# A change to a kernel

A Trainium2 kernel in raw Bass. Each change is traced through the code before it is run; then its result is given, and at the end why.

## The inputs

The reference program's inputs, by name, type and shape:

~~~text
x: float32 [8, 128, 512]
ctx_4096: float32 [8, 128, 512]
mask_1x1xSxS2_ff0: float32 [1, 1, 128, 128]
L0_xattn_Wq: float32 [512, 512]
L0_xattn_Wk: float32 [512, 128]
L0_xattn_Wv: float32 [512, 128]
L0_xattn_Wo: float32 [512, 512]
L0_ffn_W_base: float32 [512, 512]
L0_ffn_b_base: float32 [512]
L0_ffn_W_router: float32 [8, 512]
L0_ffn_A_stack: float32 [8, 16, 512]
L0_ffn_B_stack: float32 [8, 512, 16]
L1_xattn_Wq: float32 [512, 512]
L1_xattn_bq: float32 [512]
L1_xattn_Wk: float32 [512, 512]
L1_xattn_bk: float32 [512]
L1_xattn_Wv: float32 [512, 512]
L1_xattn_bv: float32 [512]
L1_xattn_interference: float32 [16, 4, 4]
L1_xattn_amp: float32 [1]
L1_xattn_Wo: float32 [512, 512]
L1_xattn_bo: float32 [512]
L1_ffn_W_base: float32 [512, 512]
L1_ffn_b_base: float32 [512]
L1_ffn_W_router: float32 [8, 512]
L1_ffn_b_router: float32 [8]
L1_ffn_lora_A: float32 [8, 512, 16]
L1_ffn_lora_B: float32 [8, 16, 512]
L2_ffn_w1: int32 [5504, 64]
L2_ffn_s1: float32 [11008]
L2_ffn_w2: int32 [5504, 64]
L2_ffn_s2: float32 [11008]
L2_ffn_w3: int32 [5504, 64]
L2_ffn_s3: float32 [11008]
L3_xattn_q_proj_w: float32 [4096, 512]
L3_xattn_k_proj_w: float32 [1024, 512]
L3_xattn_v_proj_w: float32 [1024, 512]
L3_xattn_o_proj_w: float32 [512, 4096]
L3_xattn_q_norm_w: float32 [128]
L3_xattn_k_norm_w: float32 [128]
L3_ffn_route_w: float32 [8, 512]
L3_ffn_A: float32 [8, 16, 512]
L3_ffn_Bw: float32 [8, 512, 16]
~~~

## The kernel

This version passes the check below. Parts that the changes do not touch are left out, as marked.

~~~python
from contextlib import ExitStack
import numpy as np
import concourse.bass as bass
from concourse import mybir
from concourse.alu_op_type import AluOpType as ALU
ACT = mybir.ActivationFunctionType
AX = mybir.AxisListType
F32 = mybir.dt.float32
F32R = mybir.dt.float32r
F16 = mybir.dt.float16
BF16 = mybir.dt.bfloat16
I32 = mybir.dt.int32
U32 = mybir.dt.uint32
P = 128
B = 8
D = 512
KC = D // P
TOK = B * P
HALF = TOK // 2
HB = B // 2
EPS = 1e-5
# ... lines 22 to 28 left out
def split_passes(nc, out, stationary, moving, first, last):
    for n, (s, m) in enumerate(PASSES):
        ins = nc.tensor.matmul(out, stationary[s], moving[m], start=first and n == 0, stop=last and n == 2)
    return ins
def fp(ap):
    return ap.bitcast(F32)
def load_inputs(nc, c, d):
    with ExitStack() as ctx:
        raw = ctx.enter_context(nc.sbuf_tensor("ctx_raw", [P, KC, TOK], F32))
        loaded = c.sem("in_loaded")
        ctx_loaded = c.sem("ctx_loaded")
        high = c.sem("ctx_high")
# ... lines 41 to 70 left out
    n.stats_done, n.mv_done, n.var_ready = c.sem(t + "stats_done"), c.sem(t + "mv_done"), c.sem(t + "var_ready")
# ... lines 72 to 92 left out
def norm_transpose(nc, c, d, t, xnT, bias=None):
# ... lines 94 to 161 left out
def small_head_attention(nc, c, d, layer, xnT):
# ... lines 163 to 168 left out
    SCALE = (8 if own_kv else 16) ** -0.5
    N = B * SG
    t = f"a{layer}_"
    with ExitStack() as ctx:
        def sb(name, shape, dt=F32):
            return ctx.enter_context(nc.sbuf_tensor(t + name, shape, dt))
        def pair(name, shape, dt=F32R):
            return sb(name + "_hi", shape, dt), sb(name + "_lo", shape, dt)
        def sem(name):
            return c.sem(t + name)
        kTm = pair("kTm", [P, MASKS, TOK])
        qT = pair("qT", [P, 4 if own_kv else 1, TOK])
        wq, wk, wv, wo = pair("wq", [P, KC, P]), pair("wk", [P, KC, P]), pair("wv", [P, KC, P]), pair("wo", [P, D])
# ... lines 182 to 195 left out
        prob = sb("prob", [P, 2, HALF])
        pT = pair("pT", [P, 2, HALF], F16)
        o_raw, o_inv, o_sb = sb("o_raw", [P, 2, P]), sb("o_inv", [P, 2, HEADS]), sb("o_sb", [P, 2, P])
        oT = pair("oT", [P, 2, P])
        once_loaded = sem("once_loaded")
# ... lines 201 to 208 left out
        m_full = sem("m_full")
        m_high = sem("m_high")
        m_free = sem("m_free")
# ... lines 212 to 215 left out
        s_free = sem("s_free")
        p_ready = sem("p_ready")
# ... lines 218 to 223 left out
        S, PT, OB, M = c.bank[0:2], c.bank[2:4], c.bank[4:6], c.bank[6:8]
# ... lines 225 to 227 left out
        order = (["fq", "fk", "fv", "fb"] if own_kv else []) + ["q0", "q1"] + (["k0", "k1", "v0", "v1"] if own_kv else [])
# ... lines 229 to 231 left out
        by_act = [x for x in order if x[0] != "o" and x != "fb"]
        assert len(ahead) % 2 == 0 and len(order) % 2 == 0
        def tile(g, name):
            return ahead.index(name) if name in ahead else g * len(order) + (len(ahead) + order.index(name))
        def high(g, name):
            return ahead.index(name) if name in ahead else g * len(by_act) + (len(ahead) + by_act.index(name))
        def bank_of(name):
            return M[(ahead.index(name) if name in ahead else order.index(name)) % 2]
# ... lines 240 to 270 left out
            def split(raw, parts, highs, done):
                one = c.ones[:, 0:1].broadcast_to([P, raw.shape[1]]) if raw.ndim == 2 else \
                    c.ones[:, 0:1].unsqueeze(2).broadcast_to([P, raw.shape[1], raw.shape[2]])
                nc.gpsimd.tensor_tensor(parts[0], raw, one, ALU.mult).then_inc(split_high, 1)
                pool.wait_ge(split_high, highs + 1)
                nc.gpsimd.tensor_tensor(parts[1], raw, fp(parts[0]), ALU.subtract).then_inc(done, 1)
# ... lines 277 to 315 left out
            def take(g, name):
                pe.wait_ge(m_free, tile(g, name) + 1)
                return bank_of(name)
            def transposed(g, name, w, rhs, half):
                bank = take(g, name)
                for k in range(KC):
                    ins = split_passes(nc, bank[:, :], [x[:, k, :] for x in w],
                                       [x[:, k, half * HALF:(half + 1) * HALF] for x in rhs], k == 0, k == KC - 1)
                ins.then_inc(m_full, 1)
# ... lines 325 to 478 left out
        def _(dve):
# ... lines 480 to 492 left out
            def values(g, half):
                dve.wait_ge(m_high, high(g, f"v{half}") + 1)
                for u in range(HB):
# ... lines 496 to 498 left out
                    if own_kv:
                        src = src.rearrange("p (h e m) -> p h m e", h=4, m=4)
                        first = first.rearrange("p (h m) e -> p h m e", h=4)
# ... lines 502 to 505 left out
                    ins = nc.vector.tensor_tensor(out, src, first, ALU.subtract)
# ... lines 507 to 520 left out
            with dve.Fori(0, KC) as g:
# ... lines 522 to 540 left out
                else:
                    for half in range(2):
                        dve.wait_ge(m_high, high(g, f"q{half}") + 1)
                        cols = slice(half * HALF, (half + 1) * HALF)
                        nc.vector.tensor_tensor(qT[1][:, 0, cols], bank_of(f"q{half}")[:, :], fp(qT[0][:, 0, cols]),
                                                ALU.subtract).then_inc(m_free, 1)
                for n in range(N + 5):
# ... lines 548 to 558 left out
                    if ends(n - 2) is not None:
# ... lines 560 to 562 left out
                        sums = OB[r][:, 0:HEADS * VW].rearrange("p (h w) -> p h w", w=VW)
# ... lines 564 to 567 left out
                        if own_kv:
                            out = o_sb[:, r, :].rearrange("p (h e m) -> p h m e", h=4, m=4)
                            raw = o_raw[:, r, :].rearrange("p (h m e) -> p h m e", h=4, m=4)
                            inv = o_inv[:, r, :].rearrange("p (h m) -> p h m", h=4).unsqueeze(3).broadcast_to([P, 4, 4, DV])
                        else:
                            out = o_sb[:, r, :].rearrange("p (h e) -> p h e", h=HEADS)
                            raw = o_raw[:, r, :].rearrange("p (h e) -> p h e", h=HEADS)
                            inv = o_inv[:, r, :].unsqueeze(2).broadcast_to([P, HEADS, DV])
# ... lines 576 to 588 left out
class Chain:
    def __init__(self, eng, sem, base):
        self.eng, self.sem, self.base, self.n = eng, sem, base, 0
    def __call__(self, ins):
        ins.then_inc(self.sem, 1)
        self.n += 1
        self.eng.wait_ge(self.sem, self.base + self.n)
def moe_ffn(nc, c, d, layer):
    W = HB
    base = layer != 3
# ... lines 599 to 601 left out
    with ExitStack() as ctx:
        def sb(name, shape, dt=F32):
            return ctx.enter_context(nc.sbuf_tensor(t + name, shape, dt))
        def pair(name, shape, dt=F32R):
            return sb(name + "_hi", shape, dt), sb(name + "_lo", shape, dt)
        def sem(name):
            return c.sem(t + name)
        n = layernorm_steps(nc, c, t, ctx, W)
        xnT = pair("xnT", [P, W, KC, P])
# ... lines 611 to 613 left out
        if base:
            w0_raw, w0 = sb("w0_raw", [P, KC, D]), pair("w0", [P, KC, D])
# ... lines 616 to 620 left out
        index, index_f = sb("index", [P, W, EXPERTS], U32), sb("index_f", [P, W, EXPERTS])
# ... lines 622 to 633 left out
        gap_ready, exp_ready = sem("gap_ready"), sem("exp_ready")
# ... lines 635 to 702 left out
        def _(dve):
# ... lines 704 to 713 left out
            with dve.Fori(0, B // W) as it:
# ... lines 715 to 720 left out
                for u in range(W):
                    dve.wait_ge(h_full, it * W + (u + 1))
                    if layer == 1:
                        ins = nc.vector.tensor_tensor(logits[:, u, :], c.bank[u][:, LR:NA], router_bias[:, :], ALU.add)
# ... lines 725 to 762 left out
                for u in range(W):
                    ins = nc.vector.tensor_tensor(hs[:, u, :].rearrange("p (e r) -> p e r", e=EXPERTS),
# ... lines 765 to 777 left out
def context_attention(nc, c, d):
    W = HB
    t = "a2_"
    with ExitStack() as ctx:
        def sb(name, shape, dt=F32):
            return ctx.enter_context(nc.sbuf_tensor(t + name, shape, dt))
        def pair(name, shape, dt=F32R):
            return sb(name + "_hi", shape, dt), sb(name + "_lo", shape, dt)
        def sem(name):
            return c.sem(t + name)
        n = layernorm_steps(nc, c, t, ctx, W)
        xnT = pair("xnT", [P, W, KC, P])
        raw = sb("raw", [P, W, D])
        cx = pair("cx", [P, W, D])
        minus_max, sums, inv = sb("minus_max", [P, W]), sb("sums", [P, W]), sb("inv", [P, W])
        prob = sb("prob", [P, W, P])
# ... lines 794 to 796 left out
        s_full, max_ready, p_ready, inv_ready = sem("s_full"), sem("max_ready"), sem("p_ready"), sem("inv_ready")
# ... lines 798 to 851 left out
        def _(dve):
            dve.sem_inc(added, W)
            with dve.Fori(0, B // W) as it:
# ... lines 855 to 872 left out
                for u in range(W):
                    dve.wait_ge(out_full, it * W + (u + 1))
                    xb = c.x[:, bass.ds(it * W + u, 1), :].rearrange("p a n -> p (a n)")
                    nc.vector.scalar_tensor_tensor(xb, c.bank[u][:, :], inv[:, u:u + 1], xb, ALU.mult, ALU.add).then_inc(added, 1)
def gated_ffn(nc, c, d, xnT):
    t = "f2_"
    with ExitStack() as ctx:
        def sb(name, shape, dt=F32):
            return ctx.enter_context(nc.sbuf_tensor(t + name, shape, dt))
        def pair(name, shape, dt=F32R):
            return sb(name + "_hi", shape, dt), sb(name + "_lo", shape, dt)
        def sem(name):
            return c.sem(t + name)
# ... lines 886 to 926 left out
        def _(pool):
            def scale(ch):
                pool.wait_ge(scales_loaded, ch * 96 + 96)
                for w in range(3):
                    pool.wait_ge(as_float, ch * 3 + (w + 1))
                    nc.gpsimd.tensor_tensor(weight[:, w, :], weight[:, w, :], scales[:, w, :], ALU.mult).then_inc(weight_ready, 1)
            def low(ch):
                for w in range(3):
# ... lines 935 to 938 left out
                    nc.gpsimd.tensor_tensor(parts[w][1][:, :], weight[:, w, :], fp(parts[w][0][:, :]),
                                            ALU.subtract).then_inc(w_low if w < 2 else w2_low, 1)
# ... lines 941 to 944 left out
        def _(pe):
            def chunk(ch):
                pe.wait_ge(w_low, ch * 2 + 2)
                for half in range(2):
                    pe.wait_ge(hidden_ready, ch * 2 + (half + 1))
                    for w in range(2):
                        for k in range(KC):
                            ins = split_passes(nc, UP[2 * half + w][:, :], [x[:, k * P:(k + 1) * P] for x in parts[w]],
                                               [x[:, k, half * HALF:(half + 1) * HALF] for x in xnT], k == 0, k == KC - 1)
                        ins.then_inc(up_full, 1)
                pe.wait_ge(w2_low, ch + 1)
                for b in range(B):
                    if b % HB == 0:
                        pe.wait_ge(h_low, ch * 2 + (b // HB + 1))
                    pe.wait_ge(added, ch * B + (b + 1))
                    split_passes(nc, OUT[b % 4][:, :], [x[:, b * P:(b + 1) * P] for x in hT], [x[:, :] for x in parts[2]],
                                 True, True).then_inc(out_full, 1)
            with pe.Fori(0, HCH) as ch:
                chunk(ch)
        @block.scalar
        def _(act):
            def high(ch, w):
                act.wait_ge(weight_ready, ch * 3 + (w + 1))
                nc.scalar.copy(parts[w][0][:, :], weight[:, w, :]).then_inc(w_high if w < 2 else w2_high, 1)
            def to_float(ch):
                for w in range(3):
                    act.wait_ge(unpacked, ch * 3 + (w + 1))
                    nc.scalar.copy(weight[:, w, :], packed[:, w, :]).then_inc(as_float, 1)
            def chunk(ch, more):
                if more:
# ... lines 975 to 977 left out
                for half in range(2):
# ... lines 979 to 981 left out
                    nc.scalar.copy(hT[0][:, half * HALF:(half + 1) * HALF], hidden[:, half, :]).then_inc(h_high, 1)
                if more:
                    act.wait_ge(up_full, ch * 4 + 4)
                    high(ch + 1, 0)
                    high(ch + 1, 1)
                    act.wait_ge(out_full, ch * B + B)
                    high(ch + 1, 2)
            to_float(0)
            high(0, 0)
            high(0, 1)
            high(0, 2)
            with act.Fori(0, LAST) as ch:
# ... lines 994 to 996 left out
        def _(dve):
            def unpack(ch):
                dve.wait_ge(packed_loaded, ch * 16 + 16)
                for w in range(3):
                    by = shifts[:, 0:1].broadcast_to([P, D]) if w < 2 else shifts[:, 1:1 + D]
# ... lines 1002 to 1005 left out
            def chunk(ch, more):
                if more:
                    unpack(ch + 1)
                for half in range(2):
                    dve.wait_ge(up_full, ch * 4 + (2 * half + 2))
                    dve.wait_ge(gate_ready, ch * 2 + (half + 1))
                    nc.vector.tensor_tensor(hidden[:, half, :], UP[2 * half + 1][:, :], gate[:, half, :], ALU.mult).then_inc(hidden_ready, 1)
                    dve.wait_ge(h_high, ch * 2 + (half + 1))
                    cols = slice(half * HALF, (half + 1) * HALF)
                    nc.vector.tensor_tensor(hT[1][:, cols], hidden[:, half, :], fp(hT[0][:, cols]), ALU.subtract).then_inc(h_low, 1)
                for b in range(B):
                    dve.wait_ge(out_full, ch * B + (b + 1))
                    nc.vector.tensor_tensor(c.x[:, b, :], OUT[b % 4][:, :], c.x[:, b, :], ALU.add).then_inc(added, 1)
            dve.sem_inc(hidden_ready, 2)
            dve.sem_inc(added, 4)
            dve.wait_ge(shifts_loaded, 16)
            unpack(0)
# ... lines 1023 to 1034 stand in the diff
        def pair(name, shape, dt=F32R):
            return sb(name + "_hi", shape, dt), sb(name + "_lo", shape, dt)
# ... lines 1037 to 1051 stand in the diff
        minus_max, sums, inv = sb("minus_max", [P, 3, H]), sb("sums", [P, 3, H]), sb("inv", [P, 3, H])
        prob = sb("prob", [P, 3, H, P])
        pT = pair("pT", [P, HALF])
        oT = pair("oT", [P, H, P])
        once_loaded = sem("once_loaded")
# ... lines 1057 to 1068 stand in the diff
        max_ready, exp_ready, inv_ready = sem("max_ready"), sem("exp_ready"), sem("inv_ready")
# ... lines 1070 to 1090 stand in the diff
            sp.dma_start(norms[:, :], d["L3_norms"]).then_inc(once_loaded, 16)
            sp.dma_start(mask[:, :], d["mask"]).then_inc(once_loaded, 16)
            def load(g, name, width):
                sp.dma_start(raw[:, 0:width], d[name][bass.ds(g, 1)].rearrange("a p n -> (a p) n")).then_inc(raw_loaded, 16)
            load(0, "L3_wkv", 2 * D)
            sp.wait_ge(raw_split, 1)
            load(0, "L3_wq", 4 * D)
            sp.wait_ge(raw_split, 2)
            load(0, "L3_wo", 4 * D)
            with sp.Fori(1, G) as g:
                sp.wait_ge(raw_split, g * 3)
                load(g, "L3_wkv", 2 * D)
                sp.wait_ge(raw_split, g * 3 + 1)
                load(g, "L3_wq", 4 * D)
                sp.wait_ge(raw_split, g * 3 + 2)
# ... lines 1106 to 1196 stand in the diff
                        ins.then_inc(s_full, 1)
                    if 0 <= n - 4 < N:
# ... lines 1199 to 1208 stand in the diff
                        pe.wait_ge(pT_low, g * N + (b + 1))
                        split_passes(nc, OB[b % 2][:, :], [x[:, b, :] for x in v], [x[:, :] for x in pT], True, True).then_inc(o_full, 1)
                    if 0 <= n - 2 < N:
                        b = n - 2
                        pe.wait_ge(p_ready, g * N + (b + 1))
# ... lines 1214 to 1245 stand in the diff
                            ins = nc.scalar.activation(prob[:, n % 3, h, :], prob[:, n % 3, h, :], ACT.Exp,
                                                       bias=minus_max[:, n % 3, h:h + 1], accum_out=sums[:, n % 3, h:h + 1])
                        ins.then_inc(exp_ready, 1)
                    if 0 <= n - 2 < N:
                        b = n - 2
                        act.wait_ge(pT_full, g * N + (b + 1))
                        nc.scalar.copy(pT[0][:, :], PT[b % 2][:, :]).then_inc(pT_high, 1)
                    if 0 <= n - 3 < N:
# ... lines 1254 to 1324 stand in the diff
                        nc.vector.tensor_tensor(pT[1][:, :], PT[b % 2][:, :], fp(pT[0][:, :]), ALU.subtract).then_inc(pT_low, 1)
                    if 0 <= n - 3 < N:
                        b = n - 3
                        dve.wait_ge(o_high, g * N + (b + 1))
                        nc.vector.tensor_tensor(oT[1][:, :, :], OB[b % 2][:, :].rearrange("p (h t) -> p h t", h=H),
# ... lines 1330 to 1337 stand in the diff
        in_use = []
        def new_semaphore(name):
            in_use.append(nc.alloc_semaphore(name))
            return in_use[-1]
        def clear_semaphores():
            nc.clear_and_free_semaphores(in_use)
            in_use.clear()
            nc.all_engine_barrier()
        c.sem = new_semaphore
        c.x = ctx.enter_context(nc.sbuf_tensor("x", [P, B, D], F32))
        c.ctxT = [ctx.enter_context(nc.sbuf_tensor(f"ctxT_{n}", [P, KC, TOK], F32R)) for n in ("hi", "lo")]
        c.consts = ctx.enter_context(nc.sbuf_tensor("consts_sb", [P, CONSTS], F32))
        c.ones = ctx.enter_context(nc.sbuf_tensor("ones", [P, P], F32))
        c.scratch = ctx.enter_context(nc.sbuf_tensor("scratch", [P, 1], F32))
        c.minus_half = ctx.enter_context(nc.sbuf_tensor("minus_half", [P, 40], F32))
        c.ident = c.consts[:, IDENT:IDENT + P]
        c.bank = [ctx.enter_context(nc.psum_tensor(f"bank{n}", [P, HALF], F32)) for n in range(8)]
        load_inputs(nc, c, d)
        def with_xnT(t, body, bias=None):
            with ExitStack() as inner:
                xnT = [inner.enter_context(nc.sbuf_tensor(f"{t}_{n}", [P, KC, TOK], F32R)) for n in ("xnT_hi", "xnT_lo")]
                norm_transpose(nc, c, d, t + "_", xnT, bias)
                body(xnT)
        steps = [
            lambda: with_xnT("n0", lambda xnT: small_head_attention(nc, c, d, 0, xnT)),
            lambda: moe_ffn(nc, c, d, 0),
            lambda: with_xnT("n1", lambda xnT: small_head_attention(nc, c, d, 1, xnT), "L1_bo"),
            lambda: moe_ffn(nc, c, d, 1),
            lambda: context_attention(nc, c, d),
            lambda: with_xnT("n2", lambda xnT: gated_ffn(nc, c, d, xnT)),
            lambda: with_xnT("n3", lambda xnT: wide_head_attention(nc, c, d, xnT)),
            lambda: moe_ffn(nc, c, d, 3),
        ]
        for n, step in enumerate(steps):
# ... lines 1372 to 1375 left out
def layouts(a):
# ... lines 1377 to 1381 left out
    o["ctxT"] = rows(ctx.transpose(2, 0, 1).reshape(D, TOK))
# ... lines 1383 to 1391 left out
    inter = np.broadcast_to(f["L1_xattn_interference"].reshape(KC, 4, 1, 4, 4), (KC, 4, 8, 4, 4))
    o["L1_inter"] = inter.reshape(KC, P, 4).transpose(1, 0, 2)
    o["L1_amp"] = np.broadcast_to(f["L1_xattn_amp"].reshape(1, 1), (P, 1))
# ... lines 1395 to 1423 left out
    wq = f["L3_xattn_q_proj_w"].reshape(8, 4 * P, KC, P).transpose(0, 3, 2, 1)
    o["L3_wq"] = wq.reshape(8, P, 4 * D)
    wkv = [f[f"L3_xattn_{n}_proj_w"].reshape(8, P, KC, P).transpose(0, 3, 2, 1).reshape(8, P, D) for n in "kv"]
# ... lines 1427 to 1440 left out
~~~

## The check

Each version is built for the chip and then run in the instruction-level simulator with its race detector on. The run must end, and the outputs must be finite and agree with the reference within bounds. A version can fail by a data race, a semaphore race, a deadlock, NaN or inf, wrong values, a read of memory that it has not written, or a refusal by the build. The simulator fills memory that was never written with NaN and refuses most reads of bytes that still belong to an earlier tile.

## Change 1, to the kernel above

~~~diff
--- before.py
+++ after.py
@@ -1023,12 +1023,45 @@
             with dve.Fori(0, LAST) as ch:
                 chunk(ch, True)
             chunk(LAST, False)
+class Place:
+    def __init__(self, base, names):
+        self.base, self.names = base, names
+    def __call__(self, name):
+        return self.base + self.names.index(name)
 def wide_head_attention(nc, c, d, xnT):
     G, H = 8, 4
     t = "a3_"
-    SCALE = P ** -0.5
     N = B
-    LAGS = 5
+    TICKS = N + 5
+    LATE = {0: ["q10"], 1: ["q11"], 2: ["q12", "s10"], 3: ["q13", "s11"]}
+    EARLY = {8: ["k0", "k1"], 9: ["sk0", "v0", "sk1", "v1"], 10: ["q00", "w0", "q01"],
+             11: ["r0", "q02", "s00"], 12: ["r1", "q03", "w1", "s01"]}
+    early = [x for n in sorted(EARLY) for x in EARLY[n]]
+    body = []
+    for n in range(TICKS):
+        body += [f"o{n - 4}"] if 0 <= n - 4 < N else []
+        body += LATE.get(n, []) + EARLY.get(n, [])
+    assert len(early) % 2 == 0 and len(body) % 2 == 0
+    def by_act(names):
+        return [x for x in names if x[0] in "kqw"]
+    def squares(names):
+        return [x for x in names if x[0] in "kq"]
+    class Where:
+        def __init__(self, g, last=False):
+            first = g is None
+            names = early if first else body
+            if last:
+                names = [x for x in body if x not in early]
+            def base(f):
+                return 0 if first else g * len(f(body)) + len(f(early))
+            self.tile = Place(base(list), names)
+            self.high = Place(base(by_act), by_act(names))
+            self.names = names
+        def bank(self, name):
+            return M[self.names.index(name) % 2]
+        def ring(self, name):
+            return squares(self.names).index(name) % 2
+    M = c.bank[6:8]
     with ExitStack() as ctx:
         def sb(name, shape, dt=F32):
             return ctx.enter_context(nc.sbuf_tensor(t + name, shape, dt))
@@ -1037,15 +1070,15 @@
         def sem(name):
             return c.sem(t + name)
         raw = sb("raw", [P, 4 * D])
-        wq, wo = pair("wq", [P, KC, H * P]), pair("wo", [P, H, D])
-        wkv = pair("wkv", [P, 2 * KC, P])
+        wq, wo = pair("wq", [P, KC * H * P]), pair("wo", [P, H * D])
+        wkv = pair("wkv", [P, 2 * KC * P])
         norms = sb("norms", [P, 2])
         mask = sb("mask", [P, P])
         square = sb("square", [P, 2, HALF])
         qT = pair("qT", [P, H, TOK])
         kT = pair("kT", [P, TOK])
         v = pair("v", [P, B, P])
-        held = sb("held", [P, TOK])
+        held_k, held_v = sb("held_k", [P, TOK]), sb("held_v", [P, TOK])
         diag = sb("diag", [P, HB, P])
         var_q, rq = sb("var_q", [P, B, H]), sb("rq", [P, B, H])
         var_k, rk = sb("var_k", [P, B]), sb("rk", [P, B])
@@ -1057,12 +1090,11 @@
         raw_loaded = sem("raw_loaded")
         raw_high = sem("raw_high")
         raw_split = sem("raw_split")
-        m_full, m_high = sem("m_full"), sem("m_high")
+        m_full = sem("m_full")
+        m_high = sem("m_high")
         m_free = sem("m_free")
-        ss_done = sem("ss_done")
-        var_ready = sem("var_ready")
-        rms_ready = sem("rms_ready")
-        rq_ready, diag_ready = sem("rq_ready"), sem("diag_ready")
+        rk_ready, rq_ready = sem("rk_ready"), sem("rq_ready")
+        diag_ready = sem("diag_ready")
         k_high, k_low = sem("k_high"), sem("k_low")
         s_full = sem("s_full")
         s_free = sem("s_free")
@@ -1070,21 +1102,7 @@
         p_ready = sem("p_ready")
         pT_full, pT_high, pT_low = sem("pT_full"), sem("pT_high"), sem("pT_low")
         o_full, o_high, o_low = sem("o_full"), sem("o_high"), sem("o_low")
-        S, PT, OB, M = c.bank[0:2], c.bank[2:4], c.bank[4:6], c.bank[6:8]
-        order = ["v0", "v1", "w0", "w1", "k0", "k1"] + [f"q{h}{a}" for h in range(2) for a in range(H)] + ["r0", "r1"]
-        order += [f"o{b}" for b in range(B)]
-        by_act = [x for x in order if x[0] in "wkq"]
-        squares = [x for x in order if x[0] in "kq"]
-        USES = 2 + N
-        assert len(order) % 2 == 0 and len(squares) % 2 == 0
-        def tile(g, name):
-            return g * len(order) + order.index(name)
-        def high(g, name):
-            return g * len(by_act) + by_act.index(name)
-        def squared(g, name):
-            return g * len(squares) + squares.index(name)
-        def bank_of(name):
-            return M[order.index(name) % 2]
+        S, PT, OB = c.bank[0:2], c.bank[2:4], c.bank[4:6]
         block = ctx.enter_context(nc.Block())
         @block.sync
         def _(sp):
@@ -1106,91 +1124,110 @@
                 load(g, "L3_wo", 4 * D)
         @block.gpsimd
         def _(pool):
-            def split(g, n, w, width):
-                pool.wait_ge(raw_loaded, g * 48 + (n * 16 + 16))
-                nc.gpsimd.tensor_tensor(w[0], raw[:, 0:width], c.ones[:, 0:1].broadcast_to([P, width]), ALU.mult).then_inc(raw_high, 1)
-                pool.wait_ge(raw_high, g * 3 + (n + 1))
-                nc.gpsimd.tensor_tensor(w[1], raw[:, 0:width], fp(w[0]), ALU.subtract).then_inc(raw_split, 1)
-            def flat(w):
-                return [x[:, :, :].rearrange("p a n -> p (a n)") for x in w]
-            def split_kv_q(g):
-                split(g, 0, flat(wkv), 2 * D)
-                split(g, 1, flat(wq), 4 * D)
-            def group(g):
-                split(g, 2, flat(wo), 4 * D)
-                pool.wait_ge(var_ready, g * 2 + 1)
-                nc.gpsimd.tensor_tensor(rk[:, :], var_k[:, :], c.minus_half[:, 0:B], ALU.pow).then_inc(rms_ready, 1)
-                pool.wait_ge(var_ready, g * 2 + 2)
-                nc.gpsimd.tensor_tensor(rq[:, :, :].rearrange("p b h -> p (b h)"), var_q[:, :, :].rearrange("p b h -> p (b h)"),
-                                        c.minus_half[:, 0:B * H], ALU.pow).then_inc(rms_ready, 1)
-                for b in range(B):
-                    pool.wait_ge(inv_ready, g * N + (b + 1))
-                    pool.wait_ge(exp_ready, g * N + (b + 1))
-                    nc.gpsimd.tensor_tensor(prob[:, b % 3, :, :], prob[:, b % 3, :, :],
-                                            inv[:, b % 3, :].unsqueeze(2).broadcast_to([P, H, P]), ALU.mult).then_inc(p_ready, 1)
-            split_kv_q(0)
-            group(0)
-            with pool.Fori(1, G) as g:
-                pool.wait_ge(m_free, tile(g - 1, f"o{B - 1}") + 3)
-                split_kv_q(g)
-                group(g)
+            def split(g, slab, piece):
+                w, first, pieces = ((wkv, 0, 2), (wq, 2, 4), (wo, 6, 4))[slab]
+                cols = slice(piece * D, (piece + 1) * D)
+                if piece == 0:
+                    pool.wait_ge(raw_loaded, g * 48 + (slab * 16 + 16))
+                nc.gpsimd.tensor_tensor(w[0][:, cols], raw[:, cols], c.ones[:, 0:1].broadcast_to([P, D]), ALU.mult).then_inc(raw_high, 1)
+                pool.wait_ge(raw_high, g * 10 + (first + piece + 1))
+                ins = nc.gpsimd.tensor_tensor(w[1][:, cols], raw[:, cols], fp(w[0][:, cols]), ALU.subtract)
+                if piece == pieces - 1:
+                    ins.then_inc(raw_split, 1)
+            def factors(g, w, name):
+                if name[:2] == "sk":
+                    half = int(name[2])
+                    cols = slice(half * HB, (half + 1) * HB)
+                    pool.wait_ge(m_free, w.tile(name) + 3)
+                    nc.gpsimd.tensor_tensor(rk[:, cols], var_k[:, cols], c.minus_half[:, 0:HB], ALU.pow).then_inc(rk_ready, 1)
+                elif name[0] == "s":
+                    half, j = int(name[1]), int(name[2])
+                    part = slice(half * HB, (half + 1) * HB), slice(2 * j, 2 * j + 2)
+                    pool.wait_ge(m_free, w.tile(name) + 3)
+                    nc.gpsimd.tensor_tensor(rq[:, part[0], part[1]], var_q[:, part[0], part[1]],
+                                            c.minus_half[:, 0:2 * HB].rearrange("p (b a) -> p b a", b=HB), ALU.pow).then_inc(rq_ready, 1)
+            def attention(g, w, more):
+                work = {0: [(2, 0), (2, 1)], 1: [(2, 2)], 2: [(2, 3)]}
+                if more:
+                    work |= {5: [(0, 0), (0, 1)], 6: [(1, 0)], 7: [(1, 1)], 8: [(1, 2)], 9: [(1, 3)]}
+                for n in range(TICKS):
+                    if 0 <= n - 1 < N:
+                        b = n - 1
+                        pool.wait_ge(inv_ready, g * N + (b + 1))
+                        nc.gpsimd.tensor_tensor(prob[:, b % 3, :, :], prob[:, b % 3, :, :],
+                                                inv[:, b % 3, :].unsqueeze(2).broadcast_to([P, H, P]), ALU.mult).then_inc(p_ready, 1)
+                    for name in LATE.get(n, []):
+                        factors(g, w, name)
+                    for slab, piece in work.get(n, []):
+                        if (slab, piece) == (2, 0):
+                            pool.wait_ge(m_free, w.tile.base + 2)
+                        if (slab, piece) == (1, 0):
+                            pool.wait_ge(m_free, w.tile("q13") + 3)
+                        split(g if slab == 2 else g + 1, slab, piece)
+                    if more:
+                        for name in EARLY.get(n, []):
+                            factors(g + 1, w, name)
+            for piece in range(2):
+                split(0, 0, piece)
+            for piece in range(4):
+                split(0, 1, piece)
+            for name in early:
+                factors(0, Where(None), name)
+            with pool.Fori(0, G - 1) as g:
+                attention(g, Where(g), True)
+            attention(G - 1, Where(G - 1, True), False)
         @block.tensor
         def _(pe):
-            def take(g, name):
-                pe.wait_ge(m_free, tile(g, name) + 1)
-                return bank_of(name)
-            def transposed(g, name, w, rhs, half):
-                bank = take(g, name)
+            def project(w, name, weights, rhs, half):
+                bank = w.bank(name)
                 for k in range(KC):
-                    ins = split_passes(nc, bank[:, :], [x[k] for x in w], [x[:, k, half * HALF:(half + 1) * HALF] for x in rhs],
+                    ins = split_passes(nc, bank[:, :], [x[k] for x in weights], [x[:, k, half * HALF:(half + 1) * HALF] for x in rhs],
                                        k == 0, k == KC - 1)
                 ins.then_inc(m_full, 1)
-            def sums_of_squares(g, name):
-                half = int(name[1])
-                pe.wait_ge(m_high, high(g, name) + 1)
-                for u in range(HB):
-                    b = half * HB + u
-                    out = S[0][:, b:b + 1] if name[0] == "k" else S[1][:, b * H + int(name[2]):b * H + int(name[2]) + 1]
-                    ins = nc.tensor.matmul(out, square[:, squares.index(name) % 2, u * P:(u + 1) * P], c.ones[:, 0:1],
-                                           start=True, stop=True)
-                ins.then_inc(ss_done, 1)
-            pe.wait_ge(once_loaded, 32)
-            with pe.Fori(0, G) as g:
-                pe.wait_ge(raw_split, g * 3 + 1)
-                for half in range(2):
-                    transposed(g, f"v{half}", [[x[:, KC + k, :] for k in range(KC)] for x in wkv], c.ctxT, half)
-                for half in range(2):
-                    bank = take(g, f"w{half}")
-                    pe.wait_ge(m_free, tile(g, f"v{half}") + 3)
+            def tile(g, w, name):
+                pe.wait_ge(m_free, w.tile(name) + 1)
+                bank = w.bank(name)
+                kind, half = name[0], int(name[-1] if name[:2] == "sk" else name[1])
+                if kind in "kv":
+                    if name == "k0":
+                        pe.wait_ge(raw_split, g * 3 + 1)
+                    o = 0 if kind == "k" else KC
+                    project(w, name, [[x[:, (o + k) * P:(o + k + 1) * P] for k in range(KC)] for x in wkv], c.ctxT, half)
+                elif kind == "q":
+                    if name == "q00":
+                        pe.wait_ge(raw_split, g * 3 + 2)
+                    a = int(name[2])
+                    project(w, name, [[x[:, (k * H + a) * P:(k * H + a + 1) * P] for k in range(KC)] for x in wq], xnT, half)
+                elif kind == "w":
+                    pe.wait_ge(m_free, w.tile(f"v{half}") + 3)
                     for u in range(HB):
                         b = half * HB + u
-                        ins = nc.tensor.transpose(bank[:, u * P:(u + 1) * P], held[:, b * P:(b + 1) * P], c.ident)
+                        ins = nc.tensor.transpose(bank[:, u * P:(u + 1) * P], held_v[:, b * P:(b + 1) * P], c.ident)
                     ins.then_inc(m_full, 1)
-                for half in range(2):
-                    transposed(g, f"k{half}", [[x[:, k, :] for k in range(KC)] for x in wkv], c.ctxT, half)
-                pe.wait_ge(raw_split, g * 3 + 2)
-                pe.wait_ge(s_free, g * USES + 1)
-                before = ["k0", "k1"]
-                for half in range(2):
-                    for a in range(H):
-                        transposed(g, f"q{half}{a}", [[x[:, k, a * P:(a + 1) * P] for k in range(KC)] for x in wq], xnT, half)
-                        name = before.pop(0)
-                        sums_of_squares(g, name)
-                        before.append(f"q{half}{a}")
-                for name in before:
-                    sums_of_squares(g, name)
-                for half in range(2):
-                    bank = take(g, f"r{half}")
+                elif kind == "r":
                     pe.wait_ge(diag_ready, g * 2 + (half + 1))
                     nc.tensor.matmul(bank[:, :], c.ones[:, :], diag[:, :, :].rearrange("p a n -> p (a n)"),
                                      start=True, stop=True).then_inc(m_full, 1)
-                for n in range(N + LAGS):
+                else:
+                    of = [f"k{half}"] if name[:2] == "sk" else [f"q{half}{2 * int(name[2]) + i}" for i in range(2)]
+                    pe.wait_ge(m_high, w.high(of[-1]) + 1)
+                    for i, q in enumerate(of):
+                        for u in range(HB):
+                            col = u * len(of) + i
+                            ins = nc.tensor.matmul(bank[:, col:col + 1], square[:, w.ring(q), u * P:(u + 1) * P], c.ones[:, 0:1],
+                                                   start=True, stop=True)
+                    ins.then_inc(m_full, 1)
+            def attention(g, w, more):
+                for n in range(TICKS):
                     if n < N:
-                        if n == 0:
+                        b = n
+                        if b == 0:
                             pe.wait_ge(k_low, g * 2 + 2)
-                            pe.wait_ge(m_free, tile(g, "q13") + 3)
-                        pe.wait_ge(s_free, g * USES + (n + 3))
-                        tok = slice(n * P, (n + 1) * P)
+                            pe.wait_ge(m_free, w.tile.base + 2)
+                        if b == HB:
+                            pe.wait_ge(m_free, w.tile("q13") + 3)
+                        pe.wait_ge(s_free, g * N + (n + 1))
+                        tok = slice(b * P, (b + 1) * P)
                         for h in range(H):
                             ins = split_passes(nc, S[n % 2][:, h * P:(h + 1) * P], [x[:, h, tok] for x in qT], [x[:, tok] for x in kT],
                                                True, True)
@@ -1199,10 +1236,11 @@
                         b = n - 4
                         if b == 0:
                             pe.wait_ge(raw_split, g * 3 + 3)
-                        bank = take(g, f"o{b}")
+                        pe.wait_ge(m_free, w.tile(f"o{b}") + 1)
                         pe.wait_ge(o_low, g * N + (b + 1))
                         for h in range(H):
-                            ins = split_passes(nc, bank[:, :], [x[:, h, :] for x in oT], [x[:, h, :] for x in wo], h == 0, h == H - 1)
+                            ins = split_passes(nc, w.bank(f"o{b}")[:, :], [x[:, h, :] for x in oT],
+                                               [x[:, h * D:(h + 1) * D] for x in wo], h == 0, h == H - 1)
                         ins.then_inc(m_full, 1)
                     if 0 <= n - 3 < N:
                         b = n - 3
@@ -1214,32 +1252,41 @@
                         for h in range(H):
                             ins = nc.tensor.transpose(PT[b % 2][:, h * P:(h + 1) * P], prob[:, b % 3, h, :], c.ident)
                         ins.then_inc(pT_full, 1)
+                    for name in LATE.get(n, []):
+                        tile(g, w, name)
+                    if more:
+                        for name in EARLY.get(n, []):
+                            tile(g + 1, w, name)
+            pe.wait_ge(once_loaded, 32)
+            for name in early:
+                tile(0, Where(None), name)
+            with pe.Fori(0, G - 1) as g:
+                attention(g, Where(g), True)
+            attention(G - 1, Where(G - 1, True), False)
         @block.scalar
         def _(act):
-            def copy_and_square(g, name, out, factor):
-                half = int(name[1])
-                act.wait_ge(m_full, tile(g, name) + 1)
-                if out is not None:
-                    nc.scalar.activation(out, bank_of(name)[:, :], ACT.Copy, scale=factor)
-                act.wait_ge(ss_done, squared(g, name) + 1)
-                nc.scalar.activation(square[:, squares.index(name) % 2, :], bank_of(name)[:, :], ACT.Square).then_inc(m_high, 1)
-            act.sem_inc(ss_done, 2)
-            act.wait_ge(once_loaded, 32)
-            with act.Fori(0, G) as g:
-                for half in range(2):
-                    act.wait_ge(m_full, tile(g, f"w{half}") + 1)
-                    nc.scalar.copy(v[0][:, half * HB:(half + 1) * HB, :], bank_of(f"w{half}")[:, :]
-                                   .rearrange("p (b n) -> p b n", b=HB)).then_inc(m_high, 1)
-                for half in range(2):
-                    copy_and_square(g, f"k{half}", None, None)
-                for half in range(2):
-                    for a in range(H):
-                        copy_and_square(g, f"q{half}{a}", qT[0][:, a, half * HALF:(half + 1) * HALF], norms[:, 0:1])
-                for half in range(2):
-                    act.wait_ge(m_free, tile(g, f"r{half}") + 3)
+            def tile(g, w, name):
+                kind, half = name[0], int(name[1]) if name[:2] != "sk" else 0
+                bank = w.bank(name)
+                if kind == "w":
+                    act.wait_ge(m_full, w.tile(name) + 1)
+                    nc.scalar.copy(v[0][:, half * HB:(half + 1) * HB, :], bank[:, :].rearrange("p (b n) -> p b n", b=HB)).then_inc(m_high, 1)
+                elif kind in "kq":
+                    act.wait_ge(m_full, w.tile(name) + 1)
+                    if kind == "q":
+                        nc.scalar.activation(qT[0][:, int(name[2]), half * HALF:(half + 1) * HALF], bank[:, :], ACT.Copy, scale=norms[:, 0:1])
+                    before = {"k0": "s11", "q00": "sk1", "q02": "s00", "q12": "s10"}.get(name)
+                    if name == "q10":
+                        act.wait_ge(m_full, w.tile.base)
+                    elif before in w.names:
+                        act.wait_ge(m_full, w.tile(before) + 1)
+                    nc.scalar.activation(square[:, w.ring(name), :], bank[:, :], ACT.Square).then_inc(m_high, 1)
+                elif kind == "r":
+                    act.wait_ge(m_free, w.tile(name) + 3)
                     cols = slice(half * HALF, (half + 1) * HALF)
-                    nc.scalar.copy(kT[0][:, cols], held[:, cols]).then_inc(k_high, 1)
-                for n in range(N + LAGS):
+                    nc.scalar.copy(kT[0][:, cols], held_k[:, cols]).then_inc(k_high, 1)
+            def attention(g, w, more):
+                for n in range(TICKS):
                     if n < N:
                         act.wait_ge(max_ready, g * N + (n + 1))
                         for h in range(H):
@@ -1254,71 +1301,83 @@
                         b = n - 3
                         act.wait_ge(o_full, g * N + (b + 1))
                         nc.scalar.copy(oT[0][:, :, :], OB[b % 2][:, :].rearrange("p (h t) -> p h t", h=H)).then_inc(o_high, 1)
+                    for name in LATE.get(n, []):
+                        tile(g, w, name)
+                    if more:
+                        for name in EARLY.get(n, []):
+                            tile(g + 1, w, name)
+            act.wait_ge(once_loaded, 32)
+            for name in early:
+                tile(0, Where(None), name)
+            with act.Fori(0, G - 1) as g:
+                attention(g, Where(g), True)
+            attention(G - 1, Where(G - 1, True), False)
         @block.vector
         def _(dve):
-            dve.sem_inc(m_free, 2)
-            dve.sem_inc(s_free, 2)
-            dve.wait_ge(once_loaded, 32)
-            with dve.Fori(0, G) as g:
-                for half in range(2):
-                    dve.wait_ge(m_full, tile(g, f"v{half}") + 1)
-                    nc.vector.tensor_copy(held[:, half * HALF:(half + 1) * HALF], bank_of(f"v{half}")[:, :]).then_inc(m_free, 1)
-                for half in range(2):
-                    dve.wait_ge(m_high, high(g, f"w{half}") + 1)
+            def diagonal(half):
+                nc.vector.tensor_tensor(diag[:, :, :], c.ident.unsqueeze(1).broadcast_to([P, HB, P]),
+                                        rk[:, half * HB:(half + 1) * HB].unsqueeze(2).broadcast_to([P, HB, P]),
+                                        ALU.mult).then_inc(diag_ready, 1)
+            def key_low(g, half):
+                cols = slice(half * HALF, (half + 1) * HALF)
+                dve.wait_ge(k_high, g * 2 + (half + 1))
+                nc.vector.tensor_tensor(kT[1][:, cols], held_k[:, cols], fp(kT[0][:, cols]), ALU.subtract).then_inc(k_low, 1)
+            def tile(g, w, name):
+                bank = w.bank(name)
+                if name[:2] == "sk":
+                    half = int(name[2])
+                    dve.wait_ge(m_full, w.tile(name) + 1)
+                    nc.vector.tensor_scalar(var_k[:, half * HB:(half + 1) * HB], bank[:, 0:HB], 1.0 / P, EPS,
+                                            ALU.mult, ALU.add).then_inc(m_free, 1)
+                    return
+                kind, half = name[0], int(name[1])
+                cols = slice(half * HALF, (half + 1) * HALF)
+                if kind == "s":
+                    j = int(name[2])
+                    dve.wait_ge(m_full, w.tile(name) + 1)
+                    nc.vector.tensor_scalar(var_q[:, half * HB:(half + 1) * HB, 2 * j:2 * j + 2],
+                                            bank[:, 0:2 * HB].rearrange("p (b a) -> p b a", a=2), P * EPS, None,
+                                            ALU.add).then_inc(m_free, 1)
+                    if half == 0:
+                        key_low(g, j)
+                elif kind == "v":
+                    dve.wait_ge(m_full, w.tile(name) + 1)
+                    nc.vector.tensor_copy(held_v[:, cols], bank[:, :]).then_inc(m_free, 1)
+                elif kind == "w":
                     part = slice(half * HB, (half + 1) * HB)
-                    nc.vector.tensor_tensor(v[1][:, part, :], bank_of(f"w{half}")[:, :].rearrange("p (b n) -> p b n", b=HB),
-                                            fp(v[0][:, part, :]), ALU.subtract).then_inc(m_free, 1)
-                for half in range(2):
-                    dve.wait_ge(m_high, high(g, f"k{half}") + 1)
-                    nc.vector.tensor_scalar(held[:, half * HALF:(half + 1) * HALF], bank_of(f"k{half}")[:, :], norms[:, 1:2], None,
-                                            ALU.mult).then_inc(m_free, 1)
-                for half in range(2):
-                    for a in range(H):
-                        name = f"q{half}{a}"
-                        cols = slice(half * HALF, (half + 1) * HALF)
-                        dve.wait_ge(m_high, high(g, name) + 1)
-                        nc.vector.scalar_tensor_tensor(qT[1][:, a, cols], bank_of(name)[:, :], norms[:, 0:1], fp(qT[0][:, a, cols]),
-                                                       ALU.mult, ALU.subtract).then_inc(m_free, 1)
-                        if name == "q01":
-                            dve.wait_ge(ss_done, squared(g, "k1") + 3)
-                            nc.vector.tensor_scalar(var_k[:, :], S[0][:, 0:B], 1.0 / P, EPS, ALU.mult, ALU.add).then_inc(var_ready, 1)
-                        if name == "q10":
-                            dve.wait_ge(rms_ready, g * 2 + 1)
-                            nc.vector.tensor_tensor(diag[:, :, :], c.ident.unsqueeze(1).broadcast_to([P, HB, P]),
-                                                    rk[:, 0:HB].unsqueeze(2).broadcast_to([P, HB, P]), ALU.mult).then_inc(diag_ready, 1)
-                dve.wait_ge(ss_done, squared(g, "q13") + 3)
-                nc.vector.tensor_scalar(var_q[:, :, :].rearrange("p b h -> p (b h)"), S[1][:, 0:B * H], 1.0 / P, EPS,
-                                        ALU.mult, ALU.add).then_inc(var_ready, 1)
-                dve.wait_ge(var_ready, g * 2 + 2)
-                dve.sem_inc(s_free, 2)
-                for half in range(2):
-                    dve.wait_ge(m_full, tile(g, f"r{half}") + 1)
+                    dve.wait_ge(m_high, w.high(name) + 1)
+                    nc.vector.tensor_tensor(v[1][:, part, :], bank[:, :].rearrange("p (b n) -> p b n", b=HB), fp(v[0][:, part, :]),
+                                            ALU.subtract).then_inc(m_free, 1)
+                elif kind == "k":
+                    dve.wait_ge(m_high, w.high(name) + 1)
+                    nc.vector.tensor_scalar(held_k[:, cols], bank[:, :], norms[:, 1:2], None, ALU.mult).then_inc(m_free, 1)
+                elif kind == "q":
+                    a = int(name[2])
+                    dve.wait_ge(m_high, w.high(name) + 1)
+                    nc.vector.scalar_tensor_tensor(qT[1][:, a, cols], bank[:, :], norms[:, 0:1], fp(qT[0][:, a, cols]),
+                                                   ALU.mult, ALU.subtract).then_inc(m_free, 1)
+                    if name == "q00":
+                        dve.wait_ge(rk_ready, g * 2 + 1)
+                        diagonal(0)
+                elif kind == "r":
+                    dve.wait_ge(m_full, w.tile(name) + 1)
                     if half == 0:
-                        nc.vector.tensor_tensor(diag[:, :, :], c.ident.unsqueeze(1).broadcast_to([P, HB, P]),
-                                                rk[:, HB:B].unsqueeze(2).broadcast_to([P, HB, P]), ALU.mult).then_inc(diag_ready, 1)
-                    cols = slice(half * HALF, (half + 1) * HALF)
-                    nc.vector.tensor_tensor(held[:, cols], bank_of(f"r{half}")[:, :], held[:, cols], ALU.mult).then_inc(m_free, 1)
-                for half in range(2):
-                    cols = slice(half * HALF, (half + 1) * HALF)
-                    dve.wait_ge(k_high, g * 2 + (half + 1))
-                    nc.vector.tensor_tensor(kT[1][:, cols], held[:, cols], fp(kT[0][:, cols]), ALU.subtract).then_inc(k_low, 1)
-                dve.wait_ge(rms_ready, g * 2 + 2)
-                nc.vector.tensor_scalar(rq[:, :, :], rq[:, :, :], SCALE, None, ALU.mult).then_inc(rq_ready, 1)
-                dve.wait_ge(rq_ready, g + 1)
-                for n in range(N + LAGS):
+                        dve.wait_ge(rk_ready, g * 2 + 2)
+                        diagonal(1)
+                    nc.vector.tensor_tensor(held_k[:, cols], bank[:, :], held_k[:, cols], ALU.mult).then_inc(m_free, 1)
+            def attention(g, w, more):
+                for n in range(TICKS):
                     if n < N:
                         r = n % 3
+                        if n % HB == 0:
+                            dve.wait_ge(rq_ready, g * 4 + (2 * (n // HB) + 2))
                         dve.wait_ge(s_full, g * N + (n + 1))
                         for h in range(H):
                             ins = nc.vector.scalar_tensor_tensor(prob[:, r, h, :], S[n % 2][:, h * P:(h + 1) * P], rq[:, n, h:h + 1],
                                                                  mask[:, :], ALU.mult, ALU.add)
                         ins.then_inc(s_free, 1)
-                        dve.wait_ge(s_free, g * USES + (n + 5))
+                        dve.wait_ge(s_free, g * N + (n + 3))
                         nc.vector.tensor_reduce(minus_max[:, r, :], prob[:, r, :, :], AX.X, ALU.max, negate=True).then_inc(max_ready, 1)
-                    if 0 <= n - 1 < N:
-                        r = (n - 1) % 3
-                        dve.wait_ge(exp_ready, g * N + n)
-                        nc.vector.reciprocal(inv[:, r, :], sums[:, r, :]).then_inc(inv_ready, 1)
                     if 0 <= n - 2 < N:
                         b = n - 2
                         dve.wait_ge(pT_high, g * N + (b + 1))
@@ -1330,8 +1389,24 @@
                                                 fp(oT[0][:, :, :]), ALU.subtract).then_inc(o_low, 1)
                     if 0 <= n - 4 < N:
                         b = n - 4
-                        dve.wait_ge(m_full, tile(g, f"o{b}") + 1)
-                        nc.vector.tensor_tensor(c.x[:, b, :], bank_of(f"o{b}")[:, :], c.x[:, b, :], ALU.add).then_inc(m_free, 1)
+                        dve.wait_ge(m_full, w.tile(f"o{b}") + 1)
+                        nc.vector.tensor_tensor(c.x[:, b, :], w.bank(f"o{b}")[:, :], c.x[:, b, :], ALU.add).then_inc(m_free, 1)
+                    if n < N:
+                        dve.wait_ge(exp_ready, g * N + (n + 1))
+                        nc.vector.reciprocal(inv[:, n % 3, :], sums[:, n % 3, :]).then_inc(inv_ready, 1)
+                    for name in LATE.get(n, []):
+                        tile(g, w, name)
+                    if more:
+                        for name in EARLY.get(n, []):
+                            tile(g + 1, w, name)
+            dve.sem_inc(m_free, 2)
+            dve.sem_inc(s_free, 2)
+            dve.wait_ge(once_loaded, 32)
+            for name in early:
+                tile(0, Where(None), name)
+            with dve.Fori(0, G - 1) as g:
+                attention(g, Where(g), True)
+            attention(G - 1, Where(G - 1, True), False)
 def build(nc, d, upto=range(8)):
     with ExitStack() as ctx:
         c = Chip()
~~~

### Trace

1. Hunks in order.
- Scheduling classes: `Place`, `TICKS`, `LATE`, `EARLY`, `body`, `Where` replace `order`, `tile`, `high`, `squared`. `M = c.bank[6:8]` moves up.
- Buffers: `wq`, `wo`, `wkv` become flat; `held` splits into `held_k`, `held_v`.
- Semaphores: `ss_done`, `var_ready`, `rms_ready` go; `rk_ready` is new.
- GpSimd: splits in 512-column pieces, powers per half, `prob` multiply without its `exp_ready` wait.
- PE: sums of squares move from `S` to `M` tiles; the next group's early tiles interleave with this group's attention.
- ScalarE: new `before` table guards `square`.
- VectorE: reciprocal moves to tick n; `SCALE` folds into `P * EPS`.

2. Tile numbering. `early` has 16 names: k0 k1 sk0 v0 sk1 v1 q00 w0 q01 r0 q02 s00 r1 q03 w1 s01. `body` is q10 0, q11 1, q12 2, s10 3, q13 4, s11 5, o0..o4 6-10, k0 11, k1 12, o5 13, sk0 14, v0 15, sk1 16, v1 17, o6 18, q00 19, w0 20, q01 21, o7 22, r0 23, q02 24, s00 25, r1 26, q03 27, w1 28, s01 29. That is 30. Both asserts hold. Bases are 0 for the first run, then g*30+16, so 16, 46, ..., 226. The last trip has 14 names, contiguous from 226. All bases are even, so `index % 2` alternates banks without a break. `high` has 8 early and 12 body names, base g*12+8.

3. `m_free` arithmetic. It starts at 2. Tile i waits i+1, which means tile i-2 was freed; +3 means tile i itself was freed. VectorE alone increments it, in tile order, because each tick handles `o{n-4}` before `LATE` and `EARLY`. PE uses the same order. `w.tile.base + 2` means every earlier tile is freed: 18 for g=0, 48 for g=1.

4. Does the `square` ring lose data? Squares in `body` are q10 q11 q12 q13 k0 k1 q00 q01 q02 q03, rings 0,1,0,1 and so on; six early squares keep parity. q10 overwrites q02's ring; its wait `m_full >= base` covers s01. q12 overwrites q10 and waits s10. q13 follows that. k0 and k1 overwrite q12, q13 and wait s11. q00, q01 wait sk1. q02, q03 wait s00. Every overwrite is closed.

5. Can those waits deadlock, since s10 follows q12? ScalarE holds q12 until s10 is full. PE's s10 needs q11 freed and `m_high` of q11, both from tick 1; it needs nothing of q12. s00 after q02 needs r0 freed and q01 squared. VectorE frees r0 after `rk_ready` 2, which GpSimd gives at tick 9. r1 needs q02 freed, and q02 needs s00, issued earlier on PE. No cycle.

6. The rest of the late ticks. k0 needs `raw_split` (g+1)*3+1 from GpSimd tick 5; q00 needs +2 from tick 9, where the split precedes `factors` for sk0. o5 (13) needs k0 freed at tick 8. v0 needs o5 freed, w0 needs o6, q02 needs o7; VectorE handles each o first in its tick. s01 needs q03. `key_low(g, 0)` in s00 waits `k_high` from r0, which ScalarE performs before q02. The chain is open all the way.

7. Attention ticks. PE tick n waits `pT_low` for b=n-3 and `o_low` for n-4, both VectorE tick n-1, and `p_ready` for n-2, GpSimd tick n-1. VectorE tick 0 does scores, max, then `exp_ready` 1 and reciprocal; GpSimd tick 1 uses it. At tick 2 GpSimd multiplies b=1 before blocking on s10, so tick 3 can go on. `s_free`: PE n+1, VectorE's own n+3, with initial 2 and 8 per group.

8. GpSimd no longer waits `exp_ready`. Is `prob` raced? VectorE waits `exp_ready, g * N + (n + 1)` before the reciprocal that increments `inv_ready`, so the order is transitive. `inv[n % 3]` is rewritten after `pT_high` for n-2, which follows `p_ready` for n-3. `prob[n % 3]` is rewritten after `pT_high` for n-3, seen at tick n-1.

9. Operands alive across groups. kT and qT half 0 are rewritten from ticks 10-11; scores end at tick 7, and ScalarE waits on later PE tiles. The Trainium skill's TensorE page states that matmuls complete in program order. qT half 1 is written at ticks 0-3 and read from b=4, where PE waits `q13` + 3. v half 0 is last read at tick 6 and rewritten at w0, tick 10; half 1 is last read at tick 10, rewritten at 12. `held_v` is rewritten at v0 after the previous w1 transposes. `held_k` is rewritten at k0, after `key_low` waited both `k_high`.

10. Weights. Wkv is split at tick 5 with no direct wait on its readers. GpSimd had already waited `m_free` of s11 + 3 at tick 3, covering v1. Wq waits `q13` + 3. Wo waits base + 2, covering the previous o7. `raw_high` runs 2+4+4=10 per group, firsts 0, 2, 6. Only the last piece increments `raw_split`; could an earlier low piece lag? The skill's GPSIMD page has each core finish its share before starting the next instruction, and completion joins all eight, so the last piece covers the others. Each subtract reads its high piece after a `raw_high` wait.

11. Statistics. `diag` half 1 is built after `m_full` of r0, half 0 after the earlier r1 was read. `rk_ready` counts 2 per group. `rq_ready` counts s00, s01, s10, s11: waits 4g+2 at n=0 and 4g+4 at n=4 match. `var_q` halves are rewritten after those waits. Columns `u*2+i` match `(b a)` with a=2. (sum + P*EPS)^-0.5 equals the old rms factor times P^-0.5. Flat weight indices `(k*H+a)*P` and `h*D` match the old layout.

12. Legality. GpSimd touches SBUF only; `minus_half[:, 0:8]` fits 40. VectorE takes one PSUM input per instruction. Sum columns each use `start=True`; clearing bits keeps other columns' data.

13. ones, ident, minus_half, scratch and small ones add about 1660 to the following space per partition, bytes: x 16384, ctxT 32768, xnT 32768, raw 8192, wq and wo 32768, wkv 8192, mask 512, square 4096, qT 32768, kT 8192, v 8192, held 8192, diag 2048, prob 6144, pT 4096, oT 4096, total 209408; together 211068 against about 212,800. `CONSTS` is left out; about 1,700 bytes remain for its other columns and padding. Nothing printed shows an overflow.

14. Weighing. No cycle, uncovered overwrite or wrong count was found. The riskiest new access is the `square` write of q12, closed by `act.wait_ge(m_full, w.tile(before) + 1)`. The remaining doubt is the tight SBUF total. The forecast is a pass.

Verdict before the run: it passes the check (chance of passing: 85 in 100).

### Result

The version passed the check.

## Why change 1 passed

A near version deadlocked:

~~~text
DeadlockException: Deadlock detected!
simulate(): machine quiescent with 14 timeline(s) still parked — deadlock:
  Core 0: PE waits for DVE, DVE waits for ACT, ACT waits for PE.
  The program has branches, so an instruction said to be still to come may never run.
  Core 0: PE is stuck at I-7511 (EventSemaphore, just before kernel.py:31): a3_m_free (Sem114) is 239 and must be >= 240. DVE I-8307 (TensorTensor, kernel.py:1392) would add 1, but comes 2 instructions after I-8303, where DVE is 
~~~

From that version to this one:

~~~diff
--- before.py
+++ after.py
@@ -1048,12 +1048,13 @@
         return [x for x in names if x[0] in "kq"]
     class Where:
-        def __init__(self, g):
+        def __init__(self, g, last=False):
             first = g is None
             names = early if first else body
+            if last:
+                names = [x for x in body if x not in early]
             def base(f):
                 return 0 if first else g * len(f(body)) + len(f(early))
             self.tile = Place(base(list), names)
             self.high = Place(base(by_act), by_act(names))
-            self.square = Place(base(squares), squares(names))
             self.names = names
         def bank(self, name):
@@ -1175,5 +1176,5 @@
             with pool.Fori(0, G - 1) as g:
                 attention(g, Where(g), True)
-            attention(G - 1, Where(G - 1), False)
+            attention(G - 1, Where(G - 1, True), False)
         @block.tensor
         def _(pe):
@@ -1262,5 +1263,5 @@
             with pe.Fori(0, G - 1) as g:
                 attention(g, Where(g), True)
-            attention(G - 1, Where(G - 1), False)
+            attention(G - 1, Where(G - 1, True), False)
         @block.scalar
         def _(act):
@@ -1311,5 +1312,5 @@
             with act.Fori(0, G - 1) as g:
                 attention(g, Where(g), True)
-            attention(G - 1, Where(G - 1), False)
+            attention(G - 1, Where(G - 1, True), False)
         @block.vector
         def _(dve):
@@ -1406,5 +1407,5 @@
             with dve.Fori(0, G - 1) as g:
                 attention(g, Where(g), True)
-            attention(G - 1, Where(G - 1), False)
+            attention(G - 1, Where(G - 1, True), False)
 def build(nc, d, upto=range(8)):
     with ExitStack() as ctx:
~~~

The easiest place to break was the numbering of the last group. `body` has 30 names, of which 16 are `early` tiles that belong to the next group. Group 7 has base 7*30+16 = 226 and runs with `more` False, so it makes only 14 tiles.

With `names = body`, `o5` has index 13, because `k0` and `k1` stand at 11 and 12. PE then waits `m_free >= 226+13+1 = 240`. Only tiles 0 to 10 have been freed, through `o4`, so the count is 2+226+11 = 239. These are the message's numbers: "is 239 and must be >= 240".

PE waits ahead of its transposes for b=7. ScalarE likely waits for `pT_full` and VectorE for `pT_high`, which gives the printed ring. VectorE's own `m_full` wait for `o5` also asks for 240, where 238 would be the most `o5` could bring.

In the passing version `names = [x for x in body if x not in early]` puts `o5` at 11, so the wait is 238 and is met by `o3`. The looped groups do run the early tiles, so the full `body` is right for them. The rule comes from the code: an index used as a count must count only tiles that are issued. The message confirms it.

On a chip. No chip run of this version is shown, and a pass in the simulator leaves that open.

The trace in hindsight. The forecast was right. Step 2 decided it: "The last trip has 14 names, contiguous from 226" is the property that the near version lacks, and step 3 gives the arithmetic that turns a gap into a blocked wait. The trace did not work out what `o5` would wait for without the `last` branch, and step 14 named the `square` write of q12 as the riskiest place instead. Step 13 recounts to 209408 and 1660 bytes but left `CONSTS` open, since its value is not printed; the build's acceptance settles that doubt. The pass also agrees with steps 5 to 7 on the absence of a cycle.

To carry over. When a pipelined loop's last trip is peeled and skips the next trip's work, recompute every semaphore target and bank index in that trip from the tiles it really issues, starting with the first tile after a skipped one.
